# A change to a kernel

A Trainium2 kernel in Tile. Each change is traced through the code before it is run; then its result is given, and at the end why.

## The inputs

The reference program's inputs, by name, type and shape:

~~~text
L0_attn_x: float32 [8, 256, 256]
L0_attn_Wq: float32 [256, 256]
L0_attn_bq: float32 [256]
L0_attn_Wk: float32 [64, 256]
L0_attn_bk: float32 [64]
L0_attn_Wv: float32 [64, 256]
L0_attn_bv: float32 [64]
L0_attn_Wo: float32 [256, 256]
L0_attn_bo: float32 [256]
L0_attn_q_gain: float32 [16]
L0_ffn_router_w: float32 [8, 256]
L0_ffn_gate_w: float32 [8, 512, 256]
L0_ffn_up_w: float32 [8, 512, 256]
L0_ffn_down_w: float32 [8, 256, 512]
~~~

## The kernel

This version passes the check below.

~~~python
from contextlib import ExitStack
from itertools import chain
import concourse.bass as bass
import concourse.tile as tile
from concourse import mybir
from concourse.masks import make_identity
from concourse._compat import with_exitstack
F32 = mybir.dt.float32
F16 = mybir.dt.float16
F32R = mybir.dt.float32r
BF = mybir.dt.bfloat16
I32 = mybir.dt.int32
AF = mybir.ActivationFunctionType
ALU = mybir.AluOpType
AX = mybir.AxisListType
PS = bass.MemoryType.PSUM
B, S, D = 8, 256, 256
T = B * S
NT = T // 128
H, KVH, HD = 16, 4, 16
E, I = 8, 512
LN_EPS = 1e-5
RMS_EPS = 1.1920929e-07
TOP_P = 0.9
QKV = D + 2 * KVH * HD
def rsqrt(nc, pool, v, n, name):
    y = pool.tile([128, n], F32, name=name + "_y")
    t = pool.tile([128, n], F32, name=name + "_t")
    nc.vector.tensor_scalar(y.bitcast(I32), v.bitcast(I32), 1, None, ALU.logical_shift_right)
    nc.vector.tensor_scalar(
        y.bitcast(I32), y.bitcast(I32), -1.0, float(0x5F3759DF), ALU.mult, ALU.add
    )
    for _ in range(3):
        nc.vector.tensor_tensor(t, y, y, ALU.mult)
        nc.vector.scalar_tensor_tensor(t, t, -0.5, v, ALU.mult, ALU.mult)
        nc.vector.scalar_tensor_tensor(y, t, 1.5, y, ALU.add, ALU.mult)
    return y
G = 2
TG = T // G
NG = TG // 128
CAP = 432
NJ = (CAP + 127) // 128
NH4 = NJ * 4
XW = D + E
R1 = 2
HB = 6
GL = 3
TN = (4, 6)
@with_exitstack
def macaron_kernel(ctx: ExitStack, tc: tile.TileContext, x, wqkvT, bqkv, woT, bo, q_gain,
                   rwT, wpack, rope, tri, upper, iota, tokid, out):
    nc = tc.nc
    def matmul(*args, **kw):
        tc.keep_in_program_order(nc.tensor.matmul(*args, **kw))
    def transpose(*args, **kw):
        tc.keep_in_program_order(nc.tensor.transpose(*args, **kw))
    cp = ctx.enter_context(tc.tile_pool(name="const", bufs=1))
    dp = ctx.enter_context(tc.tile_pool(name="dram", bufs=1, space=bass.MemoryType.DRAM))
    pfm = ctx.enter_context(tc.tile_pool(name="pfm", bufs=2, space=PS))
    pgu = ctx.enter_context(tc.tile_pool(name="pgu", bufs=2, space=PS))
    pfr = ctx.enter_context(tc.tile_pool(name="pfr", bufs=2, space=PS))
    pbk = ctx.enter_context(tc.tile_pool(name="pbk", bufs=2, space=PS))
    rp = ctx.enter_context(tc.tile_pool(name="r_s", bufs=1))
    xrp = ctx.enter_context(tc.tile_pool(name="r_x", bufs=2))
    gp = ctx.enter_context(tc.tile_pool(name="f_g", bufs=2))
    hp = ctx.enter_context(tc.tile_pool(name="f_h", bufs=HB))
    thp = ctx.enter_context(tc.tile_pool(name="f_t", bufs=2))
    yp = ctx.enter_context(tc.tile_pool(name="f_y", bufs=4))
    wgp = ctx.enter_context(tc.tile_pool(name="w_g", bufs=4))
    wdp = ctx.enter_context(tc.tile_pool(name="w_d", bufs=5))
    x0 = ExitStack()
    xp = x0.enter_context(tc.tile_pool(name="x0", bufs=1))
    xin = [xp.tile([128, NG, D], F32, name=f"xin{g}") for g in range(G)]
    def load_x(g):
        for h in range(4):
            r0 = g * TG + h * 256
            (nc.scalar if g or h % 2 else nc.sync).dma_start(
                xin[g][:, 2 * h:2 * h + 2, :], x[r0:r0 + 256, :].rearrange("(t p) d -> p t d", p=128))
    load_x(0)
    rw_sb = cp.tile([128, 2, E], F32, name="rw_sb")
    nc.sync.dma_start(rw_sb, rwT.rearrange("(c p) e -> p c e", p=128))
    ident = cp.tile([128, 128], F32, name="ident")
    make_identity(nc, ident)
    identr = cp.tile([128, 128], F32R, name="identr")
    nc.gpsimd.tensor_copy(identr, ident)
    identb = cp.tile([128, 128], BF, name="identb")
    nc.gpsimd.tensor_copy(identb, ident)
    io = cp.tile([128, 32], F16, name="io")
    up_b = cp.tile([128, 128], BF, name="up_b")
    one_b = cp.tile([128, 128], BF, name="one_b")
    nc.gpsimd.memset(one_b, 1.0)
    tkid = cp.tile([128, NG], F32, name="tkid")
    msk = cp.tile([128, 128], BF, name="msk")
    w3h = cp.tile([128, 2, QKV], F32R, name="w3h")
    w3l = cp.tile([128, 2, QKV], F32R, name="w3l")
    woh = cp.tile([128, 2, D], F32R, name="woh")
    wol = cp.tile([128, 2, D], F32R, name="wol")
    bb = cp.tile([128, QKV], F32, name="bb")
    bob = cp.tile([128, D], F32, name="bob")
    gn = cp.tile([128, H], F32, name="gn")
    cs = cp.tile([128, 2, 2, HD], F32, name="cs")
    with tc.tile_pool(name="ld", bufs=1) as lp:
        iof = lp.tile([128, 32], F32, name="iof")
        nc.gpsimd.dma_start(iof, iota.to_broadcast([128, 32]))
        nc.gpsimd.tensor_copy(io, iof)
        upf = lp.tile([128, 128], F32, name="upf")
        nc.gpsimd.dma_start(upf, upper)
        nc.gpsimd.tensor_copy(up_b, upf)
        nc.gpsimd.dma_start(tkid, tokid)
    def attention_consts(lp):
        mf = lp.tile([128, 128], F32, name="mf")
        nc.scalar.dma_start(mf, tri)
        nc.vector.tensor_copy(msk, mf)
        w3 = lp.tile([128, 2, QKV], F32, name="w3")
        nc.scalar.dma_start(w3, wqkvT.rearrange("(c p) n -> p c n", p=128))
        wo = lp.tile([128, 2, D], F32, name="wo")
        nc.scalar.dma_start(wo, woT.rearrange("(c p) n -> p c n", p=128))
        nc.scalar.dma_start(bb, bqkv.to_broadcast([128, QKV]))
        nc.scalar.dma_start(bob, bo.to_broadcast([128, D]))
        nc.scalar.dma_start(gn, q_gain.to_broadcast([128, H]))
        nc.scalar.dma_start(cs, rope.rearrange("(t p) s d -> p t s d", p=128))
        nc.vector.tensor_scalar(gn, gn, HD ** -0.5, None, ALU.mult)
        for w, h_, l_ in ((w3, w3h, w3l), (wo, woh, wol)):
            nc.scalar.copy(h_, w)
            nc.vector.tensor_tensor(l_, w, h_.bitcast(F32), ALU.subtract)
    wsc_h = dp.tile([E, 128, 3072], F32, name="wsc_h")
    wsc_l = dp.tile([E, 128, 3072], F32, name="wsc_l")
    acc = [[dp.tile([TG, D], F32, name=f"acc{f}_{g}") for g in range(G)] for f in range(2)]
    xnd = [[dp.tile([TG, XW], F32, name=f"xnd{f}_{g}") for g in range(G)] for f in range(2)]
    cnts = cp.tile([128, 2 * G, E], F32, name="cnts")
    def layernorm(srcs, dsts, spread=False):
        n = len(srcs)
        mv = rp.tile([128, n, 2], F32, name="ln_mv", tag=f"ln_mv{n}", bufs=2)
        for i in range(n):
            st = rp.tile([128, 6], F32, name="ln_st", bufs=2)
            nc.vector.bn_stats(st, srcs[i])
            nc.vector.bn_aggr(mv[:, i, :], st)
        v = rp.tile([128, n], F32, name="ln_v", tag=f"ln_v{n}", bufs=2)
        nc.vector.tensor_scalar(v, mv[:, :, 1], LN_EPS, None, ALU.add)
        r = rsqrt(nc, rp, v, n, f"ln{n}")
        if spread:
            nb = rp.tile([128, n], F32, name="ln_nb", tag=f"ln_nb{n}", bufs=2)
            nc.vector.scalar_tensor_tensor(nb, mv[:, :, 0], -1.0, r, ALU.mult, ALU.mult)
        for i in range(n):
            if spread and i % 2:
                nc.scalar.activation(dsts[i], srcs[i], AF.Identity, bias=nb[:, i:i + 1],
                                     scale=r[:, i:i + 1])
            else:
                nc.vector.tensor_scalar(dsts[i], srcs[i], mv[:, i, 0:1], r[:, i:i + 1],
                                        ALU.subtract, ALU.mult)
    def bank():
        return pfr.tile([128, 512], F32, name="fr")
    def bbank(dt=F32):
        return pbk.tile([128, 512], dt, name="bk")
    def fbank():
        return pfm.tile([128, 512], F32, name="fm")
    def logits(xr, k, lgs, i, bank=bank):
        tp = bank()
        tpv = tp[:, :256].rearrange("p (c n) -> p c n", c=2)
        for c in range(2):
            transpose(tpv[:, c, :], xr[:, k, c * 128:(c + 1) * 128], ident)
        xf = rp.tile([128, 2, 128], F32, name="xf", bufs=2)
        nc.scalar.copy(xf, tpv)
        yield 0.22, 0.9
        lg = tp[:, 256:256 + E]
        for c in range(2):
            matmul(lg, xf[:, c, :], rw_sb[:, c, :], start=c == 0, stop=c == 1)
        nc.vector.tensor_copy(lgs[:, i, :], lg)
        yield 0.4, 0.3
    idxs = {}
    tanhs = []
    def rows_out(f, g, i, n, xr, eng=nc.sync):
        eng.dma_start(
            xnd[f][g][i * 128:(i + n) * 128, :D].rearrange("(t p) d -> p t d", p=128), xr)
    def top_p(lgs, n):
        mx = rp.tile([128, NG], F32, name="mx")[:, :n]
        nc.vector.tensor_reduce(mx, lgs, AX.X, ALU.max)
        p = rp.tile([128, NG, E], F32, name="p")[:, :n]
        nc.vector.tensor_tensor(p, lgs, mx.unsqueeze(2).to_broadcast([128, n, E]), ALU.subtract)
        nc.scalar.activation(p, p, AF.Exp)
        sm = rp.tile([128, NG], F32, name="sm")[:, :n]
        nc.vector.tensor_reduce(sm, p, AX.X, ALU.add)
        rs = rp.tile([128, NG], F32, name="rs")[:, :n]
        nc.vector.reciprocal(rs, sm)
        nc.vector.tensor_tensor(p, p, rs.unsqueeze(2).to_broadcast([128, n, E]), ALU.mult)
        bf = rp.tile([128, NG, E, E], F32, name="bf")[:, :n]
        for e in range(E):
            if e > 0:
                nc.vector.tensor_tensor(bf[:, :, e, :e], p[:, :, :e],
                                        p[:, :, e:e + 1].to_broadcast([128, n, e]), ALU.is_ge)
            nc.vector.tensor_tensor(bf[:, :, e, e:], p[:, :, e:],
                                    p[:, :, e:e + 1].to_broadcast([128, n, E - e]), ALU.is_gt)
        nc.vector.tensor_tensor(bf, bf, p.unsqueeze(2).to_broadcast([128, n, E, E]), ALU.mult)
        cum = rp.tile([128, NG, E], F32, name="cum")[:, :n]
        nc.vector.tensor_reduce(cum, bf, AX.X, ALU.add)
        m = rp.tile([128, NG, E], F32, name="m")[:, :n]
        nc.vector.tensor_scalar(m, cum, TOP_P, None, ALU.is_le)
        return p, m
    def dispatch(f, g, lgs, hots, oeng=nc.vector):
        n = NG
        p, m = top_p(lgs, n)
        wt = rp.tile([128, n, E], F32, name="wt")
        nc.vector.scalar_tensor_tensor(wt, m, 0.25, p, ALU.mult, ALU.mult)
        nc.sync.dma_start(xnd[f][g][:, D:].rearrange("(t p) d -> p t d", p=128), wt)
        mb = rp.tile([128, n, E], BF, name="mb")
        nc.vector.tensor_copy(mb, m)
        mc = rp.tile([128, n + 1, E], BF, name="mc")
        nc.vector.memset(mc[:, 0, :], 0.0)
        for i in range(n):
            nc.vector.tensor_tensor(mc[:, i + 1, :], mc[:, i, :], mb[:, i, :], ALU.add)
        yield 0, 8
        pk = bank()
        pos = pk[:, :n * E].rearrange("p (t e) -> p t e", e=E)
        matmul(pos, up_b, mb, start=True, stop=False)
        matmul(pos, one_b, mc[:, :n, :], start=False, stop=True)
        cn = pk[:, n * E:n * E + E]
        matmul(cn, one_b, mc[:, n, :], start=True, stop=True)
        yield 0.1, 8
        cnt = cnts[:, f * G + g, :]
        nc.vector.tensor_copy(cnt, cn)
        d = rp.tile([128, n, E], F32, name="d")
        nc.vector.tensor_tensor(d, tkid.unsqueeze(2).to_broadcast([128, n, E]), pos, ALU.subtract)
        nc.vector.tensor_tensor(d, d, cnt.unsqueeze(1).to_broadcast([128, n, E]), ALU.add)
        nc.vector.copy_predicated(d, m.bitcast(I32), pos)
        pi = rp.tile([128, n, E], I32, name="pi")
        nc.vector.tensor_scalar(pi, d, 1.0 / 32, -31.0 / 64, ALU.mult, ALU.add)
        lo = rp.tile([128, n, E], F16, name="lo")
        nc.vector.scalar_tensor_tensor(lo, pi, -32.0, d, ALU.mult, ALU.add)
        hi = rp.tile([128, n, E], F16, name="hi")
        nc.vector.tensor_copy(hi, pi)
        oh, hb = hots()
        for e0 in range(0, E, 4):
            es = slice(e0, e0 + 4)
            oeng.tensor_tensor(
                hb[:, :, es], hi[:, :, es].unsqueeze(3).to_broadcast([128, n, 4, NH4]),
                io[:, :NH4].unsqueeze(1).unsqueeze(1).to_broadcast([128, n, 4, NH4]), ALU.is_equal)
            nc.vector.tensor_tensor(
                oh[:, :, es], lo[:, :, es].unsqueeze(3).to_broadcast([128, n, 4, 32]),
                io.unsqueeze(1).unsqueeze(1).to_broadcast([128, n, 4, 32]), ALU.is_equal)
            nc.vector.tensor_tensor(
                hb[:, :, es], hb[:, :, es],
                tkid.unsqueeze(2).unsqueeze(3).to_broadcast([128, n, 4, NH4]), ALU.mult)
        ip = bank()
        for e in range(E):
            yield 0.22, 0
            for i in range(n):
                matmul(ip[:32, e * NH4:(e + 1) * NH4], oh[:, i, e, :], hb[:, i, e, :],
                                 start=i == 0, stop=i == n - 1)
        idx = rp.tile([128, E, NJ], I32, name="idx", bufs=2)
        ipv = ip[:32, :E * NH4].rearrange("p (e j q) -> p q e j", e=E, q=4)
        for q in range(4):
            nc.vector.tensor_copy(idx[q * 32:(q + 1) * 32], ipv[:, q])
        idxs[f, g] = idx
    def weights(e, o, n, pool, name, raw):
        wh = pool.tile([128, n], F32R, name=name + "h")
        wl = pool.tile([128, n], F32R, name=name + "l")
        if raw is not None:
            wr = raw.tile([128, n], F32, name="wr", tag=f"wr{n}")
            nc.sync.dma_start(wr, wpack[e, :, o:o + n])
            nc.scalar.copy(wh, wr)
            (nc.gpsimd if e == 0 else nc.vector).tensor_tensor(wl, wr, wh.bitcast(F32), ALU.subtract)
            nc.sync.dma_start(wsc_h[e, :, o:o + n], wh.bitcast(F32))
            nc.sync.dma_start(wsc_l[e, :, o:o + n], wl.bitcast(F32))
        else:
            nc.sync.dma_start(wh.bitcast(F32), wsc_h[e, :, o:o + n])
            nc.sync.dma_start(wl.bitcast(F32), wsc_l[e, :, o:o + n])
        return wh, wl
    def split_x(tpv, xh, xl):
        nc.scalar.copy(xh, tpv)
        nc.vector.tensor_tensor(xl, tpv, xh.bitcast(F32), ALU.subtract)
    def up(e, i, xh, xl, n, raw=None, solo=False):
        wh, wl = weights(e, i * 512, 512, wgp, "wg", raw)
        gu = []
        for o in range(2):
            ps = (bbank() if solo and o else pgu.tile([128, 512], F32, name="gu"))[:, :n]
            k = 0
            for c in range(2):
                sl = slice(o * 256 + c * 128, o * 256 + (c + 1) * 128)
                for w_, x_ in ((wh, xh), (wh, xl), (wl, xh)):
                    matmul(ps, w_[:, sl], x_[:, c, :n], start=k == 0, stop=k == 5)
                    k += 1
            gu.append(ps)
            if o == 0:
                th = thp.tile([128, CAP], F32, name="th")[:, :n]
                tanhs.append(nc.scalar.activation(th, ps, AF.Tanh, scale=0.5))
                nc.vector.scalar_tensor_tensor(th, th, 1.0, ps, ALU.add, ALU.mult)
                yield n * 0.0025, 0
        hf = thp.tile([128, CAP], F32, name="hf")[:, :n]
        nc.vector.tensor_tensor(hf, th, gu[1], ALU.mult)
        hh = hp.tile([128, CAP], F32R, name="hh")[:, :n]
        hl = hp.tile([128, CAP], F32R, name="hl")[:, :n]
        nc.scalar.copy(hh, hf)
        nc.vector.tensor_tensor(hl, hf, hh.bitcast(F32), ALU.subtract)
        yield n * 0.0025, 0
        return hh, hl
    def wdown(e, raw=None):
        return [weights(e, 2048 + i * 256, 256, wdp, "wd", raw) for i in range(4)]
    def down(yt, hs, wd, j, r):
        n = 0
        for i in range(4):
            hh, hl = hs[i]
            wh, wl = wd[i]
            for h_, w_ in ((hh, wh), (hh, wl), (hl, wh)):
                matmul(yt[:r], h_[:, j * 128:j * 128 + r], w_, start=n == 0, stop=n == 11)
                n += 1
    ffn_done = set()
    rows = [min(128, CAP - j * 128) for j in range(NJ)]
    def gather(f, g, e):
        xg = gp.tile([128, NJ, XW], F32, name="xg")
        for j, r in enumerate(rows):
            nc.gpsimd.indirect_dma_start(
                out=xg[:r, j, :], out_offset=None, in_=xnd[f][g],
                in_offset=bass.IndirectOffsetOnAxis(ap=idxs[f, g][:r, e, j:j + 1], axis=0))
        return xg
    def new_x():
        return (gp.tile([128, 2, CAP], F32R, name="xh"), gp.tile([128, 2, CAP], F32R, name="xl"),
                gp.tile([128, NJ], F32, name="we", bufs=3))
    def turn(e, xg, half, xh, xl, we):
        j0 = half * 2
        tpv = fbank().rearrange("p (c n) -> p c n", c=2)
        w = min(256, CAP - j0 * 128)
        for j in range(j0, min(j0 + 2, NJ)):
            r = rows[j]
            for c in range(2):
                transpose(tpv[:, c, (j - j0) * 128:(j - j0) * 128 + r],
                          xg[:r, j, c * 128:(c + 1) * 128], ident[:r, :r])
            nc.vector.tensor_copy(we[:r, j:j + 1], xg[:r, j, D + e:D + e + 1])
        cols = slice(j0 * 128, j0 * 128 + w)
        split_x(tpv[:, :, :w], xh[:, :, cols], xl[:, :, cols])
    def out_rows(f, g, e, we, hs, wd, scat):
        prev = list(scat)
        scat.clear()
        idx = idxs[f, g]
        for j, r in enumerate(rows):
            yt = fbank()
            down(yt[:, :D], hs, wd, j, r)
            ys = yp.tile([128, D], F32, name="ys")
            nc.scalar.activation(ys[:r], yt[:r, :D], AF.Copy, scale=we[:r, j:j + 1])
            ins = nc.gpsimd.indirect_dma_start(
                out=acc[f][g], out_offset=bass.IndirectOffsetOnAxis(ap=idx[:r, e, j:j + 1], axis=0),
                in_=ys[:r], in_offset=None, compute_op=ALU.add)
            for o in scat:
                tc.declare_no_dep(ins.ins, o.ins, reason="one expert's rows are distinct")
            for o in prev:
                tc.add_manual_dep(
                    ins.ins, o.ins.name,
                    mybir.DependencyInfo(mybir.DependencyClass.Sync, mybir.DependencyReason.DATA),
                    reason="the same rows may be added to by the expert before")
            scat.append(ins)
            if j == NJ - 1 and e == E - 1:
                ffn_done.add((f, g))
            yield 1.3, 0
    def ffn(*parts, raw=None, solo=lambda: True):
        todo = [(f, g, e) for f, g in parts for e in range(E)]
        scat = {p: [] for p in parts}
        outs, nxt = iter(()), None
        for k, (f, g, e) in enumerate(todo):
            if nxt is None:
                yield from outs
                while (f, g) not in idxs:
                    yield 0, None
                xg = gather(f, g, e)
                yield 0, GL
                nxt = new_x()
                for half in range(2):
                    turn(e, xg, half, *nxt)
                    yield 0.45, 0
                yield 0, 1.5
            xh, xl, we = nxt
            nxt = xg = None
            hs = []
            for i in range(4):
                if xg is None and i < 2 and k + 1 < len(todo) and todo[k + 1][:2] in idxs:
                    xg = gather(*todo[k + 1])
                for n, step in enumerate(steps(up(e, i, xh, xl, CAP, raw, solo()), hs), 2 * i):
                    yield step
                    if n >= 2:
                        c = next(outs, None)
                        if c is not None:
                            yield c
                    if xg is not None and n in TN:
                        if nxt is None:
                            nxt = new_x()
                        turn(todo[k + 1][2], xg, TN.index(n), *nxt)
                        yield 0.45, 0
            outs = out_rows(f, g, e, we, hs, wdown(e, raw), scat[f, g])
        yield 0, 2
        yield from outs
    def steps(gen, hs):
        while True:
            try:
                yield next(gen)
            except StopIteration as r:
                hs.append(r.value)
                return
    def ffn_dense(xa):
        xr = xrp.tile([128, 2, D], F32, name="xr")
        layernorm([xa[:, k, :] for k in range(2)], [xr[:, k, :] for k in range(2)])
        lgs = rp.tile([128, NG, E], F32, name="lgs", bufs=2)[:, :2]
        for k in range(2):
            yield from logits(xr, k, lgs, k)
        p, m = top_p(lgs, 2)
        wt = rp.tile([128, NG, E], F32, name="wt")[:, :2]
        nc.vector.scalar_tensor_tensor(wt, m, 0.25, p, ALU.mult, ALU.mult)
        xh = gp.tile([128, 2, CAP], F32R, name="xh")
        xl = gp.tile([128, 2, CAP], F32R, name="xl")
        tpv = fbank().rearrange("p (c n) -> p c n", c=2)
        for k in range(2):
            for c in range(2):
                transpose(tpv[:, c, k * 128:(k + 1) * 128],
                                    xr[:, k, c * 128:(c + 1) * 128], ident)
        split_x(tpv, xh[:, :, :256], xl[:, :, :256])
        for e in range(E):
            hs = []
            for i in range(4):
                hs.append((yield from up(e, i, xh, xl, 256)))
            wd = wdown(e)
            ps = fbank()
            for k in range(2):
                yt = ps[:, k * 256:(k + 1) * 256]
                down(yt, hs, wd, k, 128)
                nc.vector.scalar_tensor_tensor(xa[:, k, :], yt, wt[:, k, e:e + 1], xa[:, k, :],
                                               ALU.mult, ALU.add)
    def first_route(g, lead=False):
        lgs = rp.tile([128, NG, E], F32, name="lgs", bufs=2)
        xr = xp.tile([128, NG, D], F32, name="xr0")
        for i0 in range(0, NG, 4):
            sl = range(i0, i0 + 4)
            layernorm([xin[g][:, k, :] for k in sl], [xr[:, k, :] for k in sl], spread=lead)
            yield 0, 7
            parts = [logits(xr, k, lgs, k, bank=(bank, bbank)[k % 2] if lead else bank) for k in sl]
            yield from merge(*parts) if lead else chain(*parts)
            rows_out(0, g, i0, 4, xr[:, i0:i0 + 4, :], nc.scalar if lead else nc.sync)
        nc.sync.dma_start(acc[0][g].rearrange("(t p) d -> p t d", p=128), xin[g])
        yield from dispatch(0, g, lgs, lambda: (xp.tile([128, NG, E, 32], F16, name="oh"),
                                                xp.tile([128, NG, E, NH4], F16, name="hb")))
    def merge(*streams):
        live = list(streams)
        while live:
            for s_ in list(live):
                c = next(s_, None)
                if c is None:
                    live.remove(s_)
                else:
                    yield c
    def run(*streams):
        live = [[0.0, s_] for s_ in streams]
        now = 0.0
        while live:
            ready = [q for q in live if q[0] <= now]
            if not ready:
                now = min(q[0] for q in live)
                continue
            for q in ready:
                try:
                    c, lat = next(q[1])
                except StopIteration:
                    live.remove(q)
                    break
                if lat is not None:
                    now += c
                    q[0] = now + lat
                    break
            else:
                assert len(ready) < len(live), "every stream waits for another"
                now = min(q[0] for q in live if q[0] > now)
    def attention_setup():
        with tc.issue_after(tanhs[-1].ins), tc.tile_pool(name="ld2", bufs=1) as lp:
            attention_consts(lp)
        yield 0, 0
    def second_route():
        while not tanhs:
            yield 0, None
        with tc.issue_after(tanhs[0].ins):
            load_x(1)
        yield from first_route(1)
    def delayed(t, gen):
        yield 0, t
        yield from gen
    with tc.tile_pool(name="w_r", bufs=3) as wrp:
        run(first_route(0, lead=True))
        run(delayed(R1, second_route()), delayed(60, attention_setup()), ffn((0, 0), raw=wrp))
    x0.close()
    ap_ = ctx.enter_context(tc.tile_pool(name="a_s", bufs=1))
    bp = ctx.enter_context(tc.tile_pool(name="a_b", bufs=2))
    qs = [ap_.tile([128, H, 64], F32R, name=f"qs{i}") for i in range(2)]
    ks = [ap_.tile([128, KVH, 2, 64], F32R, name=f"ks{i}") for i in range(2)]
    vs = [ap_.tile([128, KVH, 32], F32, name=f"vs{i}") for i in range(6)]
    for q_ in qs:
        nc.gpsimd.memset(q_.bitcast(F32), 0.0)
    for k_ in ks:
        nc.gpsimd.memset(k_.bitcast(F32), 1.0)
    for v_ in vs:
        nc.gpsimd.memset(v_, 0.0)
        nc.gpsimd.memset(v_[:, :, 16:17], 1.0)
    NH = H + KVH
    PB = (6, 5)
    def att_load(b):
        g, bl = b // (NG // 2), b % (NG // 2)
        xa = bp.tile([128, 2, D], F32, name="xa", bufs=3)
        nc.sync.dma_start(xa, acc[0][g][bl * S:(bl + 1) * S, :].rearrange("(i p) d -> p i d", p=128))
        return xa
    def att_qkv(b, xa):
        sp = ap_
        vt = [vs[(2 * b + i) % 6] for i in range(2)]
        xn = sp.tile([128, 2, D], F32, name="xn", tag="ro")
        layernorm([xa[:, i, :] for i in range(2)], [xn[:, i, :] for i in range(2)])
        qkv = sp.tile([128, 2, QKV], F32, name="qkv")
        yield 0, 7
        for i in range(2):
            tp = bank()
            tpv = tp[:, :256].rearrange("p (c n) -> p c n", c=2)
            for c in range(2):
                transpose(tpv[:, c, :], xn[:, i, c * 128:(c + 1) * 128], ident)
            xh = sp.tile([128, 2, 128], F32R, name="axh", bufs=2)
            xl = sp.tile([128, 2, 128], F32R, name="axl", bufs=2)
            nc.scalar.copy(xh, tpv)
            nc.vector.tensor_tensor(xl, tpv, xh.bitcast(F32), ALU.subtract)
            yield 0.22, 1.6
            qp = bank()
            n = 0
            for c in range(2):
                for x_, w_ in ((xh, w3h), (xh, w3l), (xl, w3h)):
                    matmul(qp[:, :QKV], x_[:, c, :], w_[:, c, :], start=n == 0,
                                     stop=n == 5)
                    n += 1
            nc.vector.tensor_tensor(qkv[:, i, :], qp[:, :QKV], bb, ALU.add)
            nc.gpsimd.tensor_tensor(xa[:, i, :], xa[:, i, :], bob, ALU.add)
            yield 1.0, 0
        qk = qkv[:, :, :NH * HD].rearrange("p i (h d) -> p i h d", d=HD)
        rt = sp.tile([128, 2, NH, HD], F32, name="rt")
        nc.gpsimd.tensor_tensor(rt, qk, qk, ALU.mult)
        ss = sp.tile([128, 2 * NH], F32, name="ss")
        nc.vector.tensor_reduce(ss.rearrange("p (i h) -> p i h", i=2), rt, AX.X, ALU.add)
        nc.vector.tensor_scalar(ss, ss, 1.0 / HD, RMS_EPS, ALU.mult, ALU.add)
        rr = rsqrt(nc, sp, ss, 2 * NH, "rms").rearrange("p (i h) -> p i h", i=2)
        nc.vector.tensor_tensor(rr[:, :, :H], rr[:, :, :H],
                                gn.unsqueeze(1).to_broadcast([128, 2, H]), ALU.mult)
        nc.vector.tensor_tensor(qk, qk, rr.unsqueeze(3).to_broadcast([128, 2, NH, HD]), ALU.mult)
        ro = sp.tile([128, 2, NH, HD], F32, name="ro", tag="ro")
        for i in range(2):
            cb = cs[:, i, 0, :].unsqueeze(1).to_broadcast([128, NH, HD])
            nc.vector.tensor_tensor(ro[:, i], qk[:, i], cb, ALU.mult)
            for s_ in range(2):
                sb = cs[:, i, 1, s_ * 8:s_ * 8 + 8].unsqueeze(1).to_broadcast([128, NH, 8])
                nc.gpsimd.tensor_tensor(rt[:, i, :, s_ * 8:s_ * 8 + 8],
                                        qk[:, i, :, 8 - s_ * 8:16 - s_ * 8], sb, ALU.mult)
        nc.vector.tensor_tensor(ro, ro, rt, ALU.add)
        for i in range(2):
            q_, k_, v_ = qs[i], ks[i], vt[i]
            rq, rk = ro[:, i, :H, :], ro[:, i, H:, :]
            qd = q_[:, :, 0:32].rearrange("p h (r d) -> p h r d", r=2)
            nc.scalar.copy(qd, rq.unsqueeze(2).to_broadcast([128, H, 2, HD]))
            nc.vector.tensor_tensor(q_[:, :, 32:48], rq, q_[:, :, 0:16].bitcast(F32), ALU.subtract)
            for j in range(2):
                nc.scalar.copy(k_[:, :, j, 0:16], rk)
                nc.gpsimd.tensor_tensor(k_[:, :, j, 16:32], rk, k_[:, :, j, 0:16].bitcast(F32),
                                        ALU.subtract)
                nc.scalar.copy(k_[:, :, j, 32:48], rk)
            vv = qkv[:, i, NH * HD:].rearrange("p (h d) -> p h d", d=HD)
            nc.scalar.copy(v_[:, :, 0:16], vv)
        yield 0, 12
    def att_turn(b, res):
        qT = bp.tile([128, 8, S], F32R, name="qT")
        kT = bp.tile([128, KVH, S], F32R, name="kT")
        vt = [vs[(2 * b + i) % 6] for i in range(2)]
        for i in range(2):
            q_, k_ = qs[i], ks[i]
            tok = slice(i * 128, (i + 1) * 128)
            for g2 in range(2):
                tq = pfr.tile([128, 512], F32R, name="fr")
                tqv = tq.rearrange("p (a n) -> p a n", a=4)
                for a in range(4):
                    pr = g2 * 4 + a
                    transpose(
                        tqv[:, a, :], q_[:, 2 * pr:2 * pr + 2, :].rearrange("p j d -> p (j d)"), identr)
                nc.scalar.copy(qT[:, g2 * 4:g2 * 4 + 4, tok], tqv.bitcast(F32))
                yield 0.22, 0.4
            tk = pfr.tile([128, 512], F32R, name="fr")
            tkv = tk.rearrange("p (a n) -> p a n", a=4)
            for a in range(KVH):
                transpose(tkv[:, a, :], k_[:, a, :, :].rearrange("p j d -> p (j d)"), identr)
            nc.scalar.copy(kT[:, :, tok], tkv.bitcast(F32))
            yield 0.22, 0.4
        res.extend([qT, kT, vt])
    def att_max(qT, kT):
        sp = ap_
        nm = sp.tile([128, 2, 2, 2, 8], F32R, name="nm")
        for i in range(2):
            mxt = sp.tile([128, 2, 8], F32, name="mxt", bufs=2)
            for g2 in range(KVH):
                pb = [bank().rearrange("p (a n) -> p a n", a=2) for j in range(2)]
                for a in range(2):
                    for j in range(2):
                        rows = slice(j * 64, j * 64 + 48)
                        matmul(pb[j][:, a, :], qT[rows, g2 * 2 + a, i * 128:(i + 1) * 128],
                                         kT[rows, g2, :], start=True, stop=False)
                    for j in range(2):
                        matmul(pb[j][:, a, i * 128:(i + 1) * 128], identb, msk,
                                         start=False, stop=True)
                for j in range(2):
                    nc.vector.tensor_reduce(mxt[:, j, g2 * 2:g2 * 2 + 2],
                                            pb[j][:, :, :(i + 1) * 128], AX.X, ALU.max)
                yield 0.65, 1.3
            nc.vector.tensor_scalar(nm[:, i, :, 0, :], mxt, -1.0, None, ALU.mult)
            nc.vector.scalar_tensor_tensor(nm[:, i, :, 1, :], mxt, -1.0,
                                           nm[:, i, :, 0, :].bitcast(F32), ALU.mult, ALU.subtract)
            yield 0, 0.6
            tm = pfr.tile([128, 512], F32R, name="fr")
            transpose(tm[:32, :128], nm[:, i].rearrange("p j l a -> p (j l a)"), identr)
            nmT = sp.tile([32, 128], F32R, name="nmT", bufs=2)
            nc.vector.tensor_copy(nmT, tm[:32, :128].bitcast(F32))
            for j in range(2):
                nc.sync.dma_start(qT[j * 64 + 48:j * 64 + 50, :, i * 128:(i + 1) * 128].bitcast(F32),
                                  nmT[j * 16:(j + 1) * 16, :].bitcast(F32))
            yield 0.06, 0
        yield 0, 4
    def att_scores(qT, kT, g2, ps):
        for kt in range(2):
            nq = S - kt * 128
            p_ = ap_.tile([128, 2, 2, nq], F32, name=f"p{kt}", bufs=PB[kt])
            for j in range(2):
                pb = bbank().rearrange("p (a n) -> p a n", a=2)[:, :, :nq]
                rows = slice(j * 64, j * 64 + 50)
                matmul(pb, kT[rows, g2, kt * 128:(kt + 1) * 128],
                                 qT[rows, 2 * g2:2 * g2 + 2, kt * 128:], start=True, stop=True)
                nc.scalar.activation(p_[:, j], pb, AF.Exp)
            dg = p_[:, :, :, :128].rearrange("p j a n -> p (j a) n")
            nc.gpsimd.affine_select(out=dg, in_=dg, pattern=[[0, 4], [1, 128]],
                                    compare_op=ALU.is_ge, fill=0.0, base=0,
                                    channel_multiplier=-1)
            ps[kt].append(p_)
            yield 0.43 - 0.21 * kt, 1.2
    def att_values(vt, i, ps, at):
        ot = bbank()
        for kt in range(i + 1):
            q0 = (i - kt) * 128
            for g2 in range(KVH):
                matmul(ot[g2 * 32:(g2 + 1) * 32], vt[kt][:, g2, :],
                                 ps[kt][g2][:, :, :, q0:q0 + 128], start=kt == 0, stop=kt == i)
        oT = ap_.tile([128, 4, 128], F32, name="oT", bufs=2)
        nc.scalar.copy(oT.rearrange("p h n -> p (h n)"), ot)
        yield 0.95 * (i + 1), 1.2
        ov = bbank().rearrange("p (h n) -> p h n", h=4)
        for a in range(2):
            for j in range(2):
                transpose(ov[:, 2 * a + j, :], oT[:, 2 * j + a, :], ident)
        ov = ov.rearrange("p h (g d) -> p h g d", d=32)
        rc = ap_.tile([128, 4, KVH], F32, name="rc", bufs=2)
        nc.vector.reciprocal(rc, ov[:, :, :, HD])
        nc.vector.tensor_tensor(at.rearrange("p (g h) d -> p h g d", g=KVH), ov[:, :, :, :HD],
                                rc.unsqueeze(3).to_broadcast([128, 4, KVH, HD]), ALU.mult)
        yield 0.45, 0
    def att_out(xa, at):
        sp = ap_
        for i in range(2):
            af = at[i].rearrange("p h d -> p (h d)")
            tp = bbank()
            tpv = tp[:, :256].rearrange("p (c n) -> p c n", c=2)
            for c in range(2):
                transpose(tpv[:, c, :], af[:, c * 128:(c + 1) * 128], ident)
            ah = sp.tile([128, 2, 128], F32R, name="axh", bufs=2)
            al = sp.tile([128, 2, 128], F32R, name="axl", bufs=2)
            nc.scalar.copy(ah, tpv)
            nc.vector.tensor_tensor(al, tpv, ah.bitcast(F32), ALU.subtract)
            yield 0.22, 1.5
            ow = bbank()
            n = 0
            for c in range(2):
                for a_, w_ in ((ah, woh), (ah, wol), (al, woh)):
                    matmul(ow[:, :D], a_[:, c, :], w_[:, c, :], start=n == 0, stop=n == 5)
                    n += 1
            nc.vector.tensor_tensor(xa[:, i, :], ow[:, :D], xa[:, i, :], ALU.add)
            yield 0.65, 0
    def att_next(b, xa, lgs):
        g, bl = b // (NG // 2), b % (NG // 2)
        nc.sync.dma_start(acc[1][g][bl * S:(bl + 1) * S, :].rearrange("(i p) d -> p i d", p=128), xa)
        xr = xrp.tile([128, 2, D], F32, name="xr")
        layernorm([xa[:, i, :] for i in range(2)], [xr[:, i, :] for i in range(2)])
        rows_out(1, g, 2 * bl, 2, xr)
        yield 0, 6
        for i in range(2):
            yield from logits(xr, i, lgs, 2 * bl + i)
    def att_front(b, res):
        yield from att_turn(b, res)
        yield from att_max(*res[:2])
    def att_back(xa, qT, kT, vt):
        at = [ap_.tile([128, H, HD], F32, name=f"at{i}") for i in range(2)]
        ps = [[], []]
        for g2 in range(KVH):
            yield from att_scores(qT, kT, g2, ps)
        for i in range(2):
            yield from att_values(vt, i, ps, at[i])
        yield from att_out(xa, at)
    def attend(g):
        lgs = rp.tile([128, NG, E], F32, name="lgs", bufs=2)
        bs = list(range(g * NG // 2, (g + 1) * NG // 2))
        def batch(b):
            while (0, g) not in ffn_done or b > 0 and (b - 1, 0) not in att_done:
                yield 0, None
            xa = att_load(b)
            yield 0, 3
            yield from att_qkv(b, xa)
            att_done.add((b, 0))
            while b > 0 and (b - 1, 1) not in att_done:
                yield 0, None
            st = []
            yield from att_front(b, st)
            att_done.add((b, 1))
            while b > 0 and (b - 1, 2) not in att_done:
                yield 0, None
            yield from att_back(xa, *st)
            yield from att_next(b, xa, lgs)
            att_done.add((b, 2))
            if b == bs[-1]:
                yield from dispatch(1, g, lgs, lambda: (
                    ap_.tile([128, NG, E, 32], F16, name="oh", tag="p0", bufs=PB[0]),
                    ap_.tile([128, NG, E, NH4], F16, name="hb", tag="p1", bufs=PB[1])))
        return [batch(b) for b in bs]
    att_done = set()
    def finish(g):
        nc.sync.dma_start(out[g * TG:(g + 1) * TG, :], acc[1][g])
    def finishes():
        for g in range(G):
            while (1, g) not in ffn_done:
                yield 0, None
            finish(g)
        yield 0, 0
    run(*attend(0), *attend(1), ffn((0, 1), (1, 0), (1, 1), solo=lambda: (B - 1, 2) in att_done), finishes())
    most = rp.tile([1, 1], F32, name="most")
    nc.vector.tensor_reduce(most, cnts[0:1].rearrange("p a e -> p (a e)"), AX.X, ALU.max)
    mosti = rp.tile([1, 1], I32, name="mosti")
    nc.vector.tensor_copy(mosti, most)
    over = nc.values_load(mosti, min_val=0, max_val=TG)
    with tc.If(over > CAP):
        with tc.For_i(0, T, S) as t0:
            rows = bass.ds(t0, S)
            xa = bp.tile([128, 2, D], F32, name="xa", bufs=3)
            nc.sync.dma_start(xa, x[rows, :].rearrange("(i p) d -> p i d", p=128))
            st = []
            for part in (ffn_dense(xa), att_qkv(0, xa), att_front(0, st)):
                run(part)
            run(att_back(xa, *st))
            run(ffn_dense(xa))
            nc.sync.dma_start(out[rows, :].rearrange("(i p) d -> p i d", p=128), xa)
_OUTS = [((T, D), "float32")]
def _arrays(inputs):
    import numpy as np
    g = {k[3:]: np.asarray(v) for k, v in inputs.items()}
    a = {}
    a["x"] = g["attn_x"].reshape(T, D)
    a["wqkvT"] = np.concatenate([g["attn_Wq"].T, g["attn_Wk"].T, g["attn_Wv"].T], axis=1)
    a["bqkv"] = np.concatenate([g["attn_bq"], g["attn_bk"], g["attn_bv"]])[None]
    a["woT"] = g["attn_Wo"].T
    a["bo"] = g["attn_bo"][None]
    a["q_gain"] = g["attn_q_gain"][None]
    a["rwT"] = g["ffn_router_w"].T
    gt = g["ffn_gate_w"].transpose(0, 2, 1).reshape(E, 2, 128, I).transpose(0, 2, 1, 3).reshape(E, 128, 2 * I)
    ut = g["ffn_up_w"].transpose(0, 2, 1).reshape(E, 2, 128, I).transpose(0, 2, 1, 3).reshape(E, 128, 2 * I)
    dt = g["ffn_down_w"].transpose(0, 2, 1).reshape(E, 4, 128, D).transpose(0, 2, 1, 3).reshape(E, 128, 4 * D)
    gu = np.stack([gt.reshape(E, 128, 2, 4, 128), ut.reshape(E, 128, 2, 4, 128)], axis=2)
    gu = gu.transpose(0, 1, 4, 2, 3, 5).reshape(E, 128, 4 * I)
    a["wpack"] = np.concatenate([gu, dt], axis=2)
    inv = (1.0 / np.float32(10000.0) ** (np.arange(0, HD, 2, dtype=np.float32) / np.float32(HD))).astype(np.float32)
    fr = np.outer(np.arange(S, dtype=np.float32), inv)
    c, s = np.cos(fr), np.sin(fr)
    a["rope"] = np.stack([np.concatenate([c, c], 1), np.concatenate([s, -s], 1)], 1).astype(np.float32)
    a["tri"] = np.where(np.tril(np.ones((128, 128), bool)), 0.0, -1e30).astype(np.float32)
    a["upper"] = np.triu(np.ones((128, 128), np.float32), 1)
    a["iota"] = np.arange(32, dtype=np.float32)[None]
    a["tokid"] = np.arange(TG, dtype=np.float32).reshape(NG, 128).T
    return {k: np.ascontiguousarray(v) for k, v in a.items()}
def kernel(**inputs):
    import numpy as _np
    import concourse.bacc as _bacc
    import concourse.tile as _tile
    from concourse import mybir as _mybir
    from concourse.bass_utils import run_bass_kernel_spmd as _run
    nc = _bacc.Bacc("TRN2", target_bir_lowering=False, num_devices=1)
    arrays, args = {}, []
    for name, a in _arrays(inputs).items():
        arrays[f"in_{name}_dram"] = a
        args.append(nc.dram_tensor(f"in_{name}_dram", a.shape, _mybir.dt.from_np(a.dtype), kind="ExternalInput").ap())
    for i, (shape, dtype) in enumerate(_OUTS):
        dt = _mybir.dt.from_np(_np.dtype(dtype))
        args.append(nc.dram_tensor(f"out_{i}_dram", shape, dt, kind="ExternalOutput").ap())
    with _tile.TileContext(nc) as tc:
        macaron_kernel(tc, *args)
    r = _run(nc, [arrays], core_ids=[0])
    return r.results[0]["out_0_dram"].reshape(B, S, D)
~~~

## The check

Each version is built for the chip and then run in the instruction-level simulator with its race detector on. The run must end, and the outputs must be finite and agree with the reference within bounds. A version can fail by a data race, a semaphore race, a deadlock, NaN or inf, wrong values, a read of memory that it has not written, or a refusal by the build. The simulator fills memory that was never written with NaN and refuses most reads of bytes that still belong to an earlier tile. Tile gives a tile its slot at its first write; tiles of one tag take their slots in the order in which the code first writes them, while other ready work may be reordered; a deadlock over slots is found when the kernel is built.

## Change 1, to the kernel above

~~~diff
--- before.py
+++ after.py
@@ -45,6 +45,8 @@
 R1 = 2
 HB = 6
 GL = 3
+FM, FR = 1, 3
+LT, LX, LS = 0.3, 0.6, 0.5
 TN = (4, 6)
 @with_exitstack
 def macaron_kernel(ctx: ExitStack, tc: tile.TileContext, x, wqkvT, bqkv, woT, bo, q_gain,
@@ -56,9 +58,9 @@
         tc.keep_in_program_order(nc.tensor.transpose(*args, **kw))
     cp = ctx.enter_context(tc.tile_pool(name="const", bufs=1))
     dp = ctx.enter_context(tc.tile_pool(name="dram", bufs=1, space=bass.MemoryType.DRAM))
-    pfm = ctx.enter_context(tc.tile_pool(name="pfm", bufs=2, space=PS))
+    pfm = ctx.enter_context(tc.tile_pool(name="pfm", bufs=FM, space=PS))
     pgu = ctx.enter_context(tc.tile_pool(name="pgu", bufs=2, space=PS))
-    pfr = ctx.enter_context(tc.tile_pool(name="pfr", bufs=2, space=PS))
+    pfr = ctx.enter_context(tc.tile_pool(name="pfr", bufs=FR, space=PS))
     pbk = ctx.enter_context(tc.tile_pool(name="pbk", bufs=2, space=PS))
     rp = ctx.enter_context(tc.tile_pool(name="r_s", bufs=1))
     xrp = ctx.enter_context(tc.tile_pool(name="r_x", bufs=2))
@@ -575,13 +577,13 @@
                     transpose(
                         tqv[:, a, :], q_[:, 2 * pr:2 * pr + 2, :].rearrange("p j d -> p (j d)"), identr)
                 nc.scalar.copy(qT[:, g2 * 4:g2 * 4 + 4, tok], tqv.bitcast(F32))
-                yield 0.22, 0.4
+                yield 0.22, LT
             tk = pfr.tile([128, 512], F32R, name="fr")
             tkv = tk.rearrange("p (a n) -> p a n", a=4)
             for a in range(KVH):
                 transpose(tkv[:, a, :], k_[:, a, :, :].rearrange("p j d -> p (j d)"), identr)
             nc.scalar.copy(kT[:, :, tok], tkv.bitcast(F32))
-            yield 0.22, 0.4
+            yield 0.22, LT
         res.extend([qT, kT, vt])
     def att_max(qT, kT):
         sp = ap_
@@ -589,19 +591,16 @@
         for i in range(2):
             mxt = sp.tile([128, 2, 8], F32, name="mxt", bufs=2)
             for g2 in range(KVH):
-                pb = [bank().rearrange("p (a n) -> p a n", a=2) for j in range(2)]
-                for a in range(2):
-                    for j in range(2):
-                        rows = slice(j * 64, j * 64 + 48)
-                        matmul(pb[j][:, a, :], qT[rows, g2 * 2 + a, i * 128:(i + 1) * 128],
-                                         kT[rows, g2, :], start=True, stop=False)
-                    for j in range(2):
-                        matmul(pb[j][:, a, i * 128:(i + 1) * 128], identb, msk,
-                                         start=False, stop=True)
                 for j in range(2):
+                    pb = bank().rearrange("p (a n) -> p a n", a=2)
+                    rows = slice(j * 64, j * 64 + 48)
+                    for a in range(2):
+                        matmul(pb[:, a, :], qT[rows, g2 * 2 + a, i * 128:(i + 1) * 128],
+                               kT[rows, g2, :], start=True, stop=False)
+                        matmul(pb[:, a, i * 128:(i + 1) * 128], identb, msk, start=False, stop=True)
                     nc.vector.tensor_reduce(mxt[:, j, g2 * 2:g2 * 2 + 2],
-                                            pb[j][:, :, :(i + 1) * 128], AX.X, ALU.max)
-                yield 0.65, 1.3
+                                            pb[:, :, :(i + 1) * 128], AX.X, ALU.max)
+                    yield 0.33, LX
             nc.vector.tensor_scalar(nm[:, i, :, 0, :], mxt, -1.0, None, ALU.mult)
             nc.vector.scalar_tensor_tensor(nm[:, i, :, 1, :], mxt, -1.0,
                                            nm[:, i, :, 0, :].bitcast(F32), ALU.mult, ALU.subtract)
@@ -625,12 +624,14 @@
                 matmul(pb, kT[rows, g2, kt * 128:(kt + 1) * 128],
                                  qT[rows, 2 * g2:2 * g2 + 2, kt * 128:], start=True, stop=True)
                 nc.scalar.activation(p_[:, j], pb, AF.Exp)
+                if j == 0:
+                    yield 0.22 - 0.11 * kt, LS
             dg = p_[:, :, :, :128].rearrange("p j a n -> p (j a) n")
             nc.gpsimd.affine_select(out=dg, in_=dg, pattern=[[0, 4], [1, 128]],
                                     compare_op=ALU.is_ge, fill=0.0, base=0,
                                     channel_multiplier=-1)
             ps[kt].append(p_)
-            yield 0.43 - 0.21 * kt, 1.2
+            yield 0.22 - 0.11 * kt, LS
     def att_values(vt, i, ps, at):
         ot = bbank()
         for kt in range(i + 1):
~~~

### Trace

1. The diff, hunk by hunk.
 - Constants `FM, FR = 1, 3` and `LT, LX, LS = 0.3, 0.6, 0.5`.
 - Pool `pfm` (tag `fm`) goes from 2 PSUM banks to 1; `pfr` (tag `fr`) goes from 2 to 3.
 - `att_turn`: two yields change latency 0.4 to 0.3.
 - `att_max`: two banks held together become one bank per `j`; matmul order, reduce and yield move inside the `j` loop.
 - `att_scores`: a new yield after `j == 0`; the final yield is shorter.

2. Bank total. Every tile is `[128, 512]` in a 4-byte type, 2048 bytes, one bank. 1 + 2 + 3 + 2 = 8 banks. The Trainium skill gives 8 banks of 2 KiB per partition, so the space fits exactly as before.

3. `fm` with one slot. Is any `fbank()` tile still needed by a later PE instruction when the next one is first written?
 - `turn` takes one, transposes into it, and `split_x` reads it, all before its caller yields.
 - `out_rows` takes `yt`, runs 12 matmuls in `down`, and `nc.scalar.activation(ys[:r], yt[:r, :D], ...)` reads it before `yield 1.3, 0`.
 - `ffn_dense` takes `tpv`, splits it, then one `ps` per expert, read by `scalar_tensor_tensor` before the next.
 In the `run` calls with several streams, only the ffn generator takes this tag. For j=0..3 the second `yt` waits for the ACT read of the first. That read needs a `ys` slot (4 of them), freed by a scatter that needs earlier scatters, not later PE work. For `turn`, the ACT and DVE readers write `xh`/`xl`, 2 slots; expert k+1 takes the slot of k-1, whose `up` matmuls precede in code. No cycle arises; the cost is speed.

4. Written bits in `att_max`. First trip i=0, g2=0, j=0: bank X, a=0, `start=True` over columns 0..255; then `identb, msk` with `start=False` over columns 0..127; then a=1, `start=True` over 256..511; then the mask on 256..383. Does the a=1 start spoil a=0? The Trainium skill's page on PSUM says a first matmul clears bits of the whole 2 KiB bank, not data. The a=0 sum already has its mask by then, so nothing later accumulates onto cleared bits. Last trip i=1, g2=3, j=1: masks land on 128..255 and 384..511, each directly after its own start. The reduce reads `:(i + 1) * 128`, all written. Values equal the old ones.

5. Row tiles. `rows` is 0..47 for j=0 and 64..111 for j=1. Each tile now receives one row position plus full 128-row mask matmuls. Two row positions never meet in one tile: j=1 takes a new `bank()`. The full-height mask spans the row groups of its predecessor, and the Trainium skill states that matmuls start and complete in program order. The old code also put both kinds into each bank. This closes.

6. `fr` with three slots, PE in program order. Who holds a `fr` tile across a yield with PE work still to come? `logits` does: transposes, `yield 0.22, 0.9`, then `matmul(lg, ...)`. `dispatch` holds `ip` over `yield 0.22, 0`, and `pk` over a yield, but `pk`'s later users are DVE reads only. In the lead `first_route`, `merge` keeps 4 logits alive, 2 on `fr` and 2 on `bk`; 2 ≤ 3. In `attend`, one batch at a time is in `att_next`, since back waits for `(b - 1, 2)`. So at most a logits tile, or a dispatch tile of one group plus a logits tile of the next, is pinned, leaving a slot. The new `att_max` needs one slot per step and its reader is DVE. The old shape took two at once out of two, so the new one is less exposed.

7. `att_scores`, new yield. `pb` is read by the Exp before the yield, so no `bk` tile crosses it. `p_` is half written across it, and its second half and `affine_select` follow before `ps[kt].append`. Tag counts: p0 has 4 score tiles plus `oh` = 5 ≤ 6; p1 has 4 plus `hb` = 5 ≤ 5. Unchanged, and `att_values` starts after all four `g2`. Closed.

8. Timing as correctness. `qs`/`ks` are single tiles: `att_qkv(b+1)` writes them and `att_turn(b)` reads them, yet `batch(b+1)` only waits for `(b, 0)`. Could the new latencies let the code write `qs` for b+1 before the transposes of b? Idle sums: the old front is 6·0.62 + 2·(4·1.95 + 0.66) + 4 ≈ 24.6; the new one is 6·0.52 + 2·(8·0.93 + 0.66) + 4 ≈ 23.3. `att_qkv` plus load takes about 27.6, its `qs` writes 12 before the end. With idle PE, the front is shorter than before, so the margin grows.

9. Correction to step 8: ffn steps of about 1.08 fill each wait. Old max step: 0.65 + 2·1.08 = 2.81, eight of them per i-pair, 22.5; new 0.33 + 1.08 = 1.41, sixteen, 22.6. Equal without a back stream. With back running, about 0.165 + 0.33 + 1.08 = 1.58 per new half step, 25 for sixteen, against about 2.05·8 = 16 to 22 old. The front may thus lengthen by a few units while another batch is in back. Batches 0 to 3 are an exposed run: batch 2's turn against batch 3's `qs` write. The hand count cannot settle a few units there. Batch 4 waits for `ffn_done`, which resets the drift.

10. `qT` has 2 slots: front(b+2) needs the scores of b done. Scores now take 16 steps of about 1.55, some 25 units, against roughly 16. By the estimate scores of batch 1 still end before front of batch 3 begins, which waits for `(2, 1)`; the margin is smaller than it was.

11. Race and legality. Engines and operands are the old ones; the reduce reads PSUM as before. The DMA into `qT` rows 48..49 and 112..113 is unchanged and avoids rows 0..47 and 64..111. `run` on single generators in the `If` body tolerates more yields. The new names are module constants defined before use.

12. Weighing. Banks, written bits and slots close. The riskiest change is the interleaving around `qs` (wrong values if it slips) and `qT` (a slot cycle if it slips); neither is shown to slip, with `while b > 0 and (b - 1, 1) not in att_done` and the trailing `yield 0, 12` keeping the order. The riskiest new access, the mask matmul right after its start in one bank, is closed by `start=False, stop=True` following within the same `a`. A pass is forecast, with wrong values from step 9 as the first alternative.

Verdict before the run: it passes the check (chance of passing: 68 in 100).

### Result

The version deadlocked.

~~~text
DeadlockException: Deadlock detected!
Tile mc_9992 (needed by I-9993, InstMemset from kernel.py::210) is waiting for a slot of tag 'mc' (without tag= or offset=, a tile's tag is its name) of pool 'r_s' (bufs=1); all of that tag's slots are held by mc_6828.
Tile xa_4585 (needed by I-4586, InstDMACopy from kernel.py::503) is waiting for a slot of tag 'xa' (without tag= or offset=, a tile's tag is its name) of pool 'a_b' (bufs=3); all of that tag's slots are held by xa_2859, xa_3357, xa_3953.
Tile wdh_5178 (needed by I-5180, InstDMACopy from kernel.py::267) is waiting for a slot of tag 'wdh' (without tag= or offset=, a tile's tag is its name) of pool 'w_d' (bufs=5); all of that tag's slots are held by wdh_4691, wdh_4695, wdh_4699, wdh_4703, wdh_5174.
Tile wdl_5179 (needed by I-5181, InstDMACopy from kernel.py::268) is waiting for a slot of tag 'wdl' (without tag= or offset=, a tile's tag is its name) of pool 'w_d' (bufs=5); all of that tag's slots are held by wdl_4692, wdl_4696, wdl_4700, wdl_4704, wdl_5175.
Tile we_5410 (needed by I-5414, InstTensorCopy from kernel.py::329) is waiting for a slot of tag 'we' (without tag= or offset=, a tile's tag is its name) of pool 'f_g' (bufs=3); all of that tag's slots are held by we_4041, we_4499, we_5035.
Tile wgh_5353 (needed by I-5355, InstDMACopy from kernel.py::267) is waiting for a slot of tag 'wgh' (without tag= or offset=, a tile's tag is its name) of pool 'w_g' (bufs=4); all of that tag's slots are held by wgh_4919, wgh_5106, wgh_5203, wgh_5250.
Tile wgl_5354 (needed by I-5356, InstDMACopy from kernel.py::268) is waiting for a slot of tag 'wgl' (without tag= or offset=, a tile's tag is its name) of pool 'w_g' (bufs=4); all of that tag's slots are held by wgl_4920, wgl_5107, wgl_5204, wgl_5251.
If the tiles on a line above must be live at the same time, raise bufs= for their tag or give some of them another tag.
  line 788, in kernel: with _tile.TileContext(nc) as tc:
~~~

## Trying a fix

The root line is `xa`: batch 3's load, `xa_4585`, finds its three slots held by batches 0 to 2. Batch 0's tile is freed only after `att_out` and `att_next`. `batch(b)` starts loading once `(b - 1, 0)` is done; nothing checks batch b-3. The added yields in `att_max` and `att_scores` let other streams in more often, so batch 3's transposes likely precede batch 0's `att_out` matmuls in PE program order. Those transposes need `xa_4585`; PE stops, and the `mc`, `wd`, `wg` and `we` tiles stay held. The load must wait for `(b - 3, 2)`, which also protects the six `vs` tiles; a fourth `xa` slot would not. The `qs`/`ks` overwrite and the two `qT`/`kT` slots rely on timing likewise and need gates.

~~~diff
--- before.py
+++ after.py
@@ -549,4 +549,6 @@
                                         qk[:, i, :, 8 - s_ * 8:16 - s_ * 8], sb, ALU.mult)
         nc.vector.tensor_tensor(ro, ro, rt, ALU.add)
+        while b > 0 and (b - 1, 3) not in att_done:
+            yield 0, None
         for i in range(2):
             q_, k_, v_ = qs[i], ks[i], vt[i]
@@ -685,4 +687,5 @@
     def att_front(b, res):
         yield from att_turn(b, res)
+        att_done.add((b, 3))
         yield from att_max(*res[:2])
     def att_back(xa, qT, kT, vt):
@@ -698,5 +701,6 @@
         bs = list(range(g * NG // 2, (g + 1) * NG // 2))
         def batch(b):
-            while (0, g) not in ffn_done or b > 0 and (b - 1, 0) not in att_done:
+            while ((0, g) not in ffn_done or b > 0 and (b - 1, 0) not in att_done
+                   or b > 2 and (b - 3, 2) not in att_done):
                 yield 0, None
             xa = att_load(b)
@@ -704,5 +708,6 @@
             yield from att_qkv(b, xa)
             att_done.add((b, 0))
-            while b > 0 and (b - 1, 1) not in att_done:
+            while (b > 0 and (b - 1, 1) not in att_done
+                   or b > 1 and (b - 2, 2) not in att_done):
                 yield 0, None
             st = []
~~~

Each reuse of `xa`, `vs`, `qs`, `ks`, `qT` and `kT` now follows its earlier readers in the traced order, whatever the latencies. Every new wait points to an earlier batch, so `run` cannot find all streams waiting; the `If` body uses batch 0 and passes the gates. No memory is added. The remaining risk is a second slot cycle, perhaps around the single `fm` bank or a dispatch tile, hidden by the first. Chance of passing: 83 in 100.

The patched version passed the check.

The run confirms that the slot deadlock is cured; the patched version was not run on a chip. By the code, the load gate is the hunk that bounds the live `xa` tiles to three. The other gates add more order than this fault needs. The `qT` gate waits for all of batch b-2 though its scores would do. The two late `dispatch` calls share a one-slot `mc`, ordered only by timing.

## Why change 1 failed

The deciding rule comes from the message and the code: work that waits for a slot must not stand, in an order that Tile keeps, ahead of work that the slot's release needs. PE program order is one such order here. The first-write order of a tag is another: `ln_st` is written from `xa` both in `att_qkv` and in `att_next`. The message does not show which of the two closed the cycle. The original kernel has the same starting gate in `batch(b)`; there, only the trace order that its yield numbers gave protected these lines.

On a chip. The build stops while the instructions are being ordered, so no program exists and nothing reaches a chip.

The trace in hindsight. No step counted `xa`. Steps 8 to 10 saw that code order depends on yield timing, but tested only `qs` and `qT`. Step 12 then took `while b > 0 and (b - 1, 1) not in att_done` as keeping the order; that line holds `att_front`, neither `att_load` nor the `qs` writes in `att_qkv`. Its "Banks, written bits and slots close" is false for the slots.

Step 8 relied on idle sums. For `xa`, the `att_load` and `att_qkv` of the two following batches come to about 55.3, while batch 0 needs about 47.7 before and 44.9 after the change from front through `att_out`, so idle sums point the wrong way. The yields on that path rise from 35 to 51, and each can slip behind an ffn step of about 1.08. Step 9 noticed this lengthening and left it as "cannot settle".

Counting `bufs=3` against the gate would have shown that no line bounds the live `xa` tiles. Step 12's remark that a slip around `qT` means a slot cycle was the right mechanism on the wrong tag. The bank, written-bit and `fr` steps are not contradicted by the message, and the patched version passes with those parts of the change in place.

To carry over. When a change alters the yields or latencies that decide the tracing order of generators, compare, for each tag whose tiles outlive a yield, its `bufs` with the number of its tiles that the explicit gates allow to be held at once; where only the timing numbers bound it, treat a slot deadlock as open.
